# A change to a kernel

A Trainium2 kernel in raw Bass. Each change is traced through the code before it is run; then its result is given, and at the end why.

## The inputs

From the reference program:

~~~python
kernel_name = 'mk_rec_standalone_d1_rec_r8_fe6721'
_drawn_inputs = setup_inputs
def setup_inputs(seed: int=0):
    np.random.seed(seed)
    _w = jnp.asarray
    def _rec_inputs():
        import jax
        import jax.numpy as jnp
        _rk = jax.random.key(seed)
        r_idx = jax.random.randint(jax.random.fold_in(_rk, 1), (512, 16, 20), 0, 12500, jnp.int32)
        return r_idx
    r_idx = _rec_inputs()
    def _L0_rec_setup():
        import jax, jax.numpy as jnp
        import numpy as np
        NUM_TABLES = 16
        VOCAB = 12500
        EMBED_DIM = 64
        MLP_DIMS = [NUM_TABLES * EMBED_DIM, 512, 256, 1]
        key = jax.random.key(seed)
        k_idx, k_emb, *k_mlp = jax.random.split(key, 2 + 2 * (len(MLP_DIMS) - 1))
        idx = jax.random.randint(k_idx, (1024, NUM_TABLES, 20), 0, VOCAB, dtype=jnp.int64 if jax.config.read('jax_enable_x64') else jnp.int32)
        emb = jax.random.normal(k_emb, (NUM_TABLES, VOCAB, EMBED_DIM), dtype=jnp.float32) * 0.01
        Ws, bs = ([], [])
        for i, (d0, d1) in enumerate(zip(MLP_DIMS, MLP_DIMS[1:])):
            Ws.append(jax.random.normal(k_mlp[2 * i], (d0, d1), dtype=jnp.float32) * (1.0 / np.sqrt(d0)))
            bs.append(jax.random.normal(k_mlp[2 * i + 1], (d1,), dtype=jnp.float32) * 0.01)
        return {'idx': idx, 'emb': emb, 'W0': Ws[0], 'b0': bs[0], 'W1': Ws[1], 'b1': bs[1], 'W2': Ws[2], 'b2': bs[2]}
    _L0_rec_all = _L0_rec_setup()
    _L0_rec_in = {k: v for k, v in _L0_rec_all.items() if k in ('emb', 'W0', 'b0', 'W1', 'b1', 'W2', 'b2')}
    del _L0_rec_all
    return {'r_idx': r_idx, 'L0_rec_emb': _L0_rec_in['emb'], 'L0_rec_W0': _L0_rec_in['W0'], 'L0_rec_b0': _L0_rec_in['b0'], 'L0_rec_W1': _L0_rec_in['W1'], 'L0_rec_b1': _L0_rec_in['b1'], 'L0_rec_W2': _L0_rec_in['W2'], 'L0_rec_b2': _L0_rec_in['b2']}
def setup_inputs(seed=0):
    import zlib
    import numpy as np
    out = dict(_drawn_inputs(seed))
    spreads = {}
    factors = {}
    for name, (base, spread) in spreads.items():
        noise = np.random.default_rng([zlib.crc32(name.encode()), seed]).standard_normal(out[name].shape)
        drawn = base * np.exp(spread * noise) if base else spread * noise
        out[name] = jnp.asarray(drawn.astype(out[name].dtype))
    for name, factor in factors.items():
        out[name] = (out[name] * factor).astype(out[name].dtype)
    return out
~~~

## The kernel

This version passes the check below. Lines that stand in the diff are not repeated here, as marked.

~~~python
from contextlib import ExitStack
import concourse.bass as bass
from concourse import mybir
ALU = mybir.AluOpType
ACT = mybir.ActivationFunctionType
F32 = mybir.dt.float32
I32 = mybir.dt.int32
U32 = mybir.dt.uint32
BF16 = mybir.dt.bfloat16
F8E3 = mybir.dt.float8e3
P = 128
F8E3_ONE = 64.0
def embedding_bags_mlp(nc, r_idx, emb, W0, b0, W1, b1, W2, b2, out):
    B, T, J = r_idx.shape
    _, V, D = emb.shape
    H0, H1 = W0.shape[1], W1.shape[1]
    M0, M1 = H0 // P, H1 // P
    BT = B // P
    TD = 10
    TU = TD // 2
    TG = T - TD
    C = TG // 2
    G = C * BT
    JS = J // 2
    SLOT_ROWS = 2 * JS
    CH = -(-V // P)
    CH += CH % 2
    PC = 14
    NP = CH // PC
    F = 3
    Y = -(-B // (4 * F))
    YP = Y + Y % 2
    X = 2 * Y
    BH = F * X
    BS = 5
    STEPS = -(-Y // BS)
    ACT_STEPS = (3, 6)
# ... lines 38 to 49 stand in the diff
    emb_rows = emb.rearrange("t v d -> (t v) d")
    with ExitStack() as ctx:
        def sb(name, shape, dt):
            return ctx.enter_context(nc.sbuf_tensor(name, shape, dt))
        def psum(name):
            return ctx.enter_context(nc.psum_tensor(name, [P, 512], F32))
        def sem(name):
            return ctx.enter_context(nc.semaphore(name))
        counts = [sb(f"counts{hb}", [P, X, CH], I32) for hb in range(2)]
        count_bytes = [c[:].rearrange("p x h -> p (x h)").bitcast(F8E3)
                       .rearrange("p (x h f) -> p x h f", h=CH, f=4) for c in counts]
        values = sb("values", [P, 3, PC * D], F32)
        values_hi = [values[:, k, :].bitcast(BF16).rearrange("p (n w) -> p n w", w=2)[:, :, 1] for k in range(3)]
        rest = sb("rest", [P, 2, PC * D], F32)
        rest_hi = [rest[:, k, :].bitcast(BF16).rearrange("p (n w) -> p n w", w=2)[:, :, 1] for k in range(2)]
        hi_mid = sb("hi_mid", [P, NP, PC, 2, D], BF16)
        lo = sb("lo", [P, NP, PC * D], BF16)
        onehot_q = sb("onehot_q", [P, P, YP], BF16)
        onehot_h = sb("onehot_h", [P, CH, YP], BF16)
        number = sb("number", [P, P, YP], BF16)
        index_q = sb("index_q", [P, TD, 2 * YP], BF16)
        index_h = sb("index_h", [P, TD, 2 * YP], BF16)
        worth = sb("worth", [P, 1], F32)
        part_sum = sb("part_sum", [P, 2, BH], F32)
        dense_sum = sb("dense_sum", [P, TD // 2 * 2 * BH], F32)
        rows = sb("rows", [P, 2, JS, 2 * D], F32)
        slot_sum = sb("slot_sum", [P, 2, 2 * D], F32)
        gathered_sum = sb("gathered_sum", [P, G * P], F32)
        identity = sb("identity", [P, P], F32)
        idx_in = sb("idx_in", [P, BT, T * J], I32)
        idx_rows = sb("idx_rows", [P, G * 2 * SLOT_ROWS], I32)
        idx_now = sb("idx_now", [P, 2, SLOT_ROWS], I32)
        part_no = sb("part_no", [P, 4], I32)
        part_f = sb("part_f", [P, 4], F32)
        bag_no = sb("bag_no", [P, 3, BT], I32)
        bag_f = sb("bag_f", [P, 2, BT], F32)
# ... lines 86 to 108 stand in the diff
        assert (TU + C) * H0 <= X * CH
        hidden = hi_mid[:].rearrange("p k c a d -> p (k c a d)").bitcast(F32)
        h0 = hidden[:, 0:M0 * B].rearrange("p (m b) -> p m b", b=B)
        h1 = hidden[:, M0 * B:(M0 + M1) * B].rearrange("p (m b) -> p m b", b=B)
        assert (M0 + M1) * B <= CH * D
        ps_sum = [psum(f"ps_sum{hb}") for hb in range(2)]
        ps_count = [[psum(f"ps_count{k}_{g}") for g in range(2)] for k in range(2)]
# ... lines 116 to 121 stand in the diff
        zeroed = sem("zeroed")
        identity_made = sem("identity_made")
        pads_zeroed = sem("pads_zeroed")
        gather_idx_made = sem("gather_idx_made")
        idx_copied = sem("idx_copied")
        group_opened = sem("group_opened")
        landed = [sem(f"landed{s}") for s in range(2)]
        slot_summed = sem("slot_summed")
# ... lines 130 to 140 stand in the diff
        worth_made = sem("worth_made")
        piece_landed = [sem(f"piece_landed{k}") for k in range(NP)]
        piece_used = sem("piece_used")
        rest_made = sem("rest_made")
        lo_made = sem("lo_made")
        hi_made = sem("hi_made")
        mid_made = sem("mid_made")
        onehot_h_made = sem("onehot_h_made")
        onehot_h_weighed = sem("onehot_h_weighed")
        onehot_q_made = sem("onehot_q_made")
        counted = sem("counted")
        kept = [sem("kept_act"), sem("kept_dve")]
        half_summed = sem("half_summed")
        part_kept = sem("part_kept")
        half_kept = sem("half_kept")
        pe_gate = sem("pe_gate")
        weights_landed = sem("weights_landed")
        w0_landed = sem("w0_landed")
        h0_summed = sem("h0_summed")
        h0_ready = sem("h0_ready")
        h1_summed = sem("h1_summed")
        h1_ready = sem("h1_ready")
        y_summed = sem("y_summed")
        y_ready = sem("y_ready")
        out_landed = sem("out_landed")
        def table_piece(t, k):
            v = emb_rows[bass.ds(t * V, P * CH), :] if not isinstance(t, int) else emb_rows[t * V:t * V + P * CH, :]
            return v.rearrange("(p h) d -> p (h d)", h=CH)[:, k * PC * D:(k + 1) * PC * D]
        block = ctx.enter_context(nc.Block())
        @block.sync
        def _(sp):
            sp.dma_start(idx_in[:], r_idx.rearrange("(n p) t j -> p n (t j)", p=P)).then_inc(idx_landed, 16)
            def load_piece(t, k):
                if k == 0 and not (isinstance(t, int) and t == 0):
                    for taken in (rest_made, hi_made):
                        sp.wait_ge(taken, NP * t)
                elif k >= 3 or not (isinstance(t, int) and t == 0):
                    for taken in (rest_made, hi_made):
                        sp.wait_ge(taken, NP * t + k - 2)
                sp.dma_start(values[:, k % 3, :], table_piece(t, k)).then_inc(piece_landed[k], 16)
            for k in range(3):
                load_piece(0, k)
            sp.dma_start(w1[:], W1.rearrange("(c p) n -> p c n", p=P)).then_inc(weights_landed, 16)
            with nc.allow_non_contiguous_dma(reason="a few hundred values, once"):
                sp.dma_start(bias0[:], b0.rearrange("(c p) -> p c", p=P)).then_inc(weights_landed, 16)
                sp.dma_start(bias1[:], b1.rearrange("(c p) -> p c", p=P)).then_inc(weights_landed, 16)
                sp.dma_start(w2[:], W2.rearrange("(c p) n -> p (c n)", p=P)).then_inc(weights_landed, 16)
            sp.dma_start(bias2[:], b2.rearrange("(a n) -> a n", a=1)).then_inc(weights_landed, 16)
            for k in range(3, NP):
                load_piece(0, k)
            with sp.Fori(1, TD) as t:
                for k in range(NP):
                    load_piece(t, k)
            sp.wait_ge(half_summed, TD)
            for a in range(2):
                sp.dma_start(w0_dense[a * D:(a + 1) * D, :, :],
                             W0[a * TU * D:(a + 1) * TU * D].rearrange("(t p) n -> p t n", p=D)).then_inc(w0_landed, 16)
            sp.dma_start(w0_gathered, W0[TD * D:T * D].rearrange("(c p) n -> p c n", p=P)).then_inc(w0_landed, 16)
            sp.wait_ge(y_ready, 2)
            sp.dma_start(out.rearrange("(a n) -> a n", a=1), y[:]).then_inc(out_landed, 16)
            sp.wait_ge(out_landed, 16)
        @block.gpsimd
        def _(pool):
            nc.gpsimd.iota(bag_no[:, 0, :], [[P, BT]], base=0, channel_multiplier=1).then_inc(numbers_made, 1)
            nc.gpsimd.iota(part_no[:, 0:1], [[0, 1]], base=0, channel_multiplier=1).then_inc(numbers_made, 1)
            nc.gpsimd.iota(y_no[:], [[Y, 2], [1, YP]], base=0, channel_multiplier=0,
# ... lines 207 to 215 stand in the diff
                                    base=0, pattern=[[-1, P]], channel_multiplier=1).then_inc(identity_made, 1)
            with pool.Fori(0, G) as i:
                for s in range(2):
                    pool.wait_ge(slot_summed, 2 * i + s + 1)
                    pool.wait_ge(idx_copied, 2 * i + s + 1)
                    pool.sem_inc(group_opened, 1)
                    for a in range(2):
                        for j in range(JS):
                            nc.gpsimd.indirect_dma_start(
                                rows[:, s, j, a * D:(a + 1) * D], None, emb_rows,
                                bass.IndirectOffsetOnAxis(
                                    ap=idx_now[:, s, a * JS + j:a * JS + j + 1].bitcast(U32), axis=0),
                            ).then_inc(landed[s], 16)
        @block.vector
        def _(dve):
            def next_indices(g, s):
# ... lines 232 to 294 stand in the diff
                    dve.wait_ge(mid_made, NP * t + k - 1)
                elif not isinstance(t, int) or t > 0:
                    dve.wait_ge(mid_made, NP * t)
                nc.vector.tensor_tensor(rest[:, k % 2, :], values[:, k % 3, :], values_hi[k % 3],
                                        ALU.subtract).then_inc(rest_made, 1)
                dve.wait_ge(rest_made, NP * t + k + 1)
                dve.wait_ge(piece_used, NP * t + k + 1)
                nc.vector.tensor_tensor(lo[:, k, :], rest[:, k % 2, :], rest_hi[k % 2],
                                        ALU.subtract).then_inc(lo_made, 1)
            def sum_slot(g, s):
                dve.wait_ge(landed[s], 16 * SLOT_ROWS * g + 16 * SLOT_ROWS)
                if not isinstance(g, int) or g < G - 1:
                    next_indices(g + 1, s)
                if not isinstance(g, int) or g > 0:
                    dve.wait_ge(bag_summed, g)
                nc.vector.tensor_reduce(slot_sum[:, s, :], rows[:, s, :, :].rearrange("p j e -> p e j"),
                                        axis=mybir.AxisListType.X, op=ALU.add).then_inc(slot_summed, 1)
            def one_hots(t, hb):
                if not (isinstance(t, int) and t == 0 and hb == 0):
                    dve.wait_ge(counted, (2 * t + hb) * STEPS)
                def of(index, n):
                    v = index[:, bass.ds(t, 1), hb * YP:(hb + 1) * YP] if not isinstance(t, int) \
                        else index[:, t:t + 1, hb * YP:(hb + 1) * YP]
                    return v.to_broadcast([P, n, YP])
                nc.vector.tensor_tensor(onehot_h[:], number[:, 0:CH, :], of(index_h, CH),
                                        ALU.is_equal).then_inc(onehot_h_made, 1)
                nc.vector.tensor_tensor(onehot_q[:], number[:], of(index_q, P),
                                        ALU.is_equal).then_inc(onehot_q_made, 1)
            def keep(t, hb, s):
                if s in ACT_STEPS:
                    return
                n = min(BS, Y - s * BS)
                dve.wait_ge(counted, (2 * t + hb) * STEPS + s + 1)
                nc.vector.tensor_copy(counts[hb][:, 2 * s * BS + 1:2 * (s * BS + n):2, :],
                                      ps_count[s % 2][1][:, 0:n * CH].rearrange("p (y h) -> p y h", h=CH)
                                      ).then_inc(kept[1], 1)
            def keep_sum(t, hb, upper):
                dve.wait_ge(part_kept, 2 * t + hb + 1)
                at = (2 * (t - TU * upper) + hb) * BH
                where = slice(D * upper, D * upper + D)
                dst = dense_sum[where, bass.ds(at, BH)] if not isinstance(t, int) else dense_sum[where, at:at + BH]
# ... lines 336 to 358 stand in the diff
                    if s in SPLIT_AFTER[0]:
# ... lines 360 to 366 stand in the diff
                        keep(t + 1, 0, s)
                        if s in SPLIT_AFTER[1]:
# ... lines 369 to 383 stand in the diff
            act.sem_inc(slot_summed, 2)
            act.sem_inc(bag_free, 1)
# ... lines 386 to 405 stand in the diff
            def split(t, k):
                act.wait_ge(piece_landed[k], 16 * t + 16)
                act.wait_ge(piece_used, NP * t + k + 1)
                nc.scalar.activation(hi_mid[:, k, :, 0, :], values_hi[k % 3].rearrange("p (c d) -> p c d", d=D),
                                     ACT.Copy).then_inc(hi_made, 1)
                act.wait_ge(rest_made, NP * t + k + 1)
                nc.scalar.activation(hi_mid[:, k, :, 1, :], rest_hi[k % 2].rearrange("p (c d) -> p c d", d=D),
                                     ACT.Copy).then_inc(mid_made, 1)
            def keep(t, hb, s):
                n = min(BS, Y - s * BS)
                act.wait_ge(counted, (2 * t + hb) * STEPS + s + 1)
                for g in range(2 if s in ACT_STEPS else 1):
                    last = nc.scalar.activation(counts[hb][:, 2 * s * BS + g:2 * (s * BS + n) - 1 + g:2, :],
                                                ps_count[s % 2][g][:, 0:n * CH].rearrange("p (y h) -> p y h", h=CH),
                                                ACT.Copy)
                last.then_inc(kept[0], 1)
            def keep_sum(t, hb):
                if hb == 0:
                    act.wait_ge(half_summed, t + 1)
                else:
                    act.wait_ge(piece_used, NP * t + 2 * NP)
                act.wait_ge(half_kept, 2 * t + hb + 1)
                nc.scalar.activation(part_sum[D:P, hb, :], ps_sum[hb][D:P, 0:BH], ACT.Copy,
                                     scale=F8E3_ONE / J).then_inc(part_kept, 1)
            def keep_bag(g):
                act.wait_ge(bag_summed, g + 1)
                dst = gathered_sum[:, bass.ds(g * P, P)] if not isinstance(g, int) else gathered_sum[:, g * P:(g + 1) * P]
# ... lines 433 to 443 stand in the diff
                    if s in SPLIT_AFTER[0]:
# ... lines 445 to 459 stand in the diff
            table_steps(TD - 1, True)
            def layers(n, b0_, b1_):
                for m in range(M0):
                    act.wait_ge(h0_summed, n * M0 + m + 1)
                    nc.scalar.activation(h0[:, m, b0_:b1_], ps_h0[m][:, b0_:b1_], ACT.Relu,
                                         bias=bias0[:, m:m + 1]).then_inc(h0_ready, 1)
                for m in range(M1):
                    act.wait_ge(h1_summed, n * M1 + m + 1)
                    nc.scalar.activation(h1[:, m, b0_:b1_], ps_sum[m][:, b0_:b1_], ACT.Relu,
                                         bias=bias1[:, m:m + 1]).then_inc(h1_ready, 1)
                act.wait_ge(y_summed, n + 1)
                nc.scalar.activation(y[:, b0_:b1_], ps_y[0:1, b0_:b1_], ACT.Identity, bias=bias2[:]).then_inc(y_ready, 1)
            act.wait_ge(weights_landed, 16 * 5)
            for g in range(TD, G - 1):
                keep_bag(g)
            layers(0, 0, B - P)
            keep_bag(G - 1)
# ... lines 477 to 494 stand in the diff
                    pe.wait_ge(onehot_h_weighed, 2 * t + hb + 1)
                    pe.wait_ge(onehot_q_made, 2 * t + hb + 1)
                if s >= 2:
                    pe.wait_ge(kept[0], (2 * t + hb) * STEPS + s - 1)
                    pe.wait_ge(kept[1], (2 * t + hb) * DVE_STEPS + s - 1 - sum(x <= s - 2 for x in ACT_STEPS))
                for yy in range(n):
                    for g in range(2):
                        last = nc.tensor.matmul(ps_count[s % 2][g][:, yy * CH:(yy + 1) * CH],
                                                onehot_q[64 * g:64 * g + F * J, :, s * BS + yy],
                                                onehot_h[64 * g:64 * g + F * J, :, s * BS + yy],
                                                start=True, stop=True)
                last.then_inc(counted, 1)
            def turn_bags(g):
                pe.wait_ge(slot_summed, 2 * g + 4)
                pe.wait_ge(bag_free, g + 1)
                for s in range(2):
                    last = nc.tensor.matmul(ps_bag[:, 0:P], slot_sum[:, s, :], identity[:],
                                            start=(s == 0), stop=(s == 1))
                last.then_inc(bag_summed, 1)
            def half(t, hb, following):
                for k, steps in zip(kept, (STEPS, DVE_STEPS)):
                    pe.wait_ge(k, (2 * t + hb + 1) * steps)
# ... lines 517 to 522 stand in the diff
                    if hb == 0:
                        for made in (mid_made, lo_made):
                            pe.wait_ge(made, NP * t + k + 1)
                            pe.sem_inc(pe_gate, 1)
                    for c in range(PC):
                        nc.tensor.matmul(ps_sum[hb][:, 0:BH], hi_mid[:, k, c, :, :].rearrange("p a d -> p (a d)"),
                                         count_bytes[hb][:, :, k * PC + c, 0:F],
# ... lines 530 to 536 stand in the diff
                        last = nc.tensor.matmul(ps_sum[hb][odd * D:(odd + 1) * D, 0:BH], lo[:, k, c * D:(c + 1) * D],
                                                count_bytes[hb][:, :, k * PC + c, 0:F],
                                                start=False, stop=(k == NP - 1 and c >= PC - 2))
                    if hb == 1:
# ... lines 541 to 551 stand in the diff
            half(TD - 1, 0, (TD - 1, 1))
            half(TD - 1, 1, None)
            pe.wait_ge(w0_landed, 16 * 3)
            pe.wait_ge(half_kept, 2 * TD + 2)
            for m in range(M0):
                for t in range(TU):
                    nc.tensor.matmul(ps_h0[m][:, 0:B], w0_dense[:, t, m * P:(m + 1) * P],
                                     dense_sum[:, t * 2 * BH:t * 2 * BH + B], start=(t == 0), stop=False)
            def add_group(g):
                c, n = g // BT, g % BT
                pe.wait_ge(bag_free, g + 2)
                for m in range(M0):
                    last = nc.tensor.matmul(ps_h0[m][:, n * P:(n + 1) * P], w0_gathered[:, c, m * P:(m + 1) * P],
                                            gathered_sum[:, g * P:(g + 1) * P], start=False, stop=(g >= G - 2),
                                            skip_group_check=(g == G - 1))
                    if g >= G - 2:
                        last.then_inc(h0_summed, 1)
            def layers(n, b0_, b1_):
                for m in range(M1):
                    for c in range(M0):
                        pe.wait_ge(h0_ready, n * M0 + c + 1)
                        last = nc.tensor.matmul(ps_sum[m][:, b0_:b1_], w1[:, c, m * P:(m + 1) * P],
                                                h0[:, c, b0_:b1_], start=(c == 0), stop=(c == M0 - 1))
                    last.then_inc(h1_summed, 1)
                for c in range(M1):
                    pe.wait_ge(h1_ready, n * M1 + c + 1)
                    last = nc.tensor.matmul(ps_y[0:1, b0_:b1_], w2[:, c:c + 1], h1[:, c, b0_:b1_],
                                            start=(c == 0), stop=(c == M1 - 1))
                last.then_inc(y_summed, 1)
            for g in range(TD):
                add_group(g)
            for g in range(TD, G - 1):
                turn_bags(g)
                add_group(g)
            pe.wait_ge(weights_landed, 16 * 5)
            layers(0, 0, B - P)
            turn_bags(G - 1)
            add_group(G - 1)
            layers(1, B - P, B)
_INS = ["r_idx", "L0_rec_emb", "L0_rec_W0", "L0_rec_b0", "L0_rec_W1", "L0_rec_b1", "L0_rec_W2", "L0_rec_b2"]
def kernel(**inputs):
    import numpy as _np
    import concourse.bacc as _bacc
    from concourse import mybir as _mybir
    from concourse.bass_utils import run_bass_kernel_spmd as _run
    nc = _bacc.Bacc("TRN2", target_bir_lowering=False, num_devices=1)
    arrays, args = {}, []
    for name in _INS:
        a = _np.ascontiguousarray(inputs[name])
        arrays[f"in_{name}"] = a
        args.append(nc.dram_tensor(f"in_{name}", a.shape, _mybir.dt.from_np(a.dtype), kind="ExternalInput").ap())
    n = inputs["r_idx"].shape[0]
    args.append(nc.dram_tensor("out_y", (n,), _mybir.dt.float32, kind="ExternalOutput").ap())
    embedding_bags_mlp(nc, *args)
    r = _run(nc, [arrays], core_ids=[0])
    return r.results[0]["out_y"]
~~~

## The check

Each version is built for the chip and then run in the instruction-level simulator with its race detector on. The run must end, and the outputs must be finite and agree with the reference within bounds. A version can fail by a data race, a semaphore race, a deadlock, NaN or inf, wrong values, a read of memory that it has not written, or a refusal by the build. The simulator fills memory that was never written with NaN and refuses most reads of bytes that still belong to an earlier tile.

## Change 1, to the kernel above

~~~diff
--- before.py
+++ after.py
@@ -38,12 +38,13 @@
     DVE_STEPS = STEPS - len(ACT_STEPS)
     SPLIT_AFTER = ((0, 2, 4, 6), (4, 6))
     assert 2 * D == P and B % P == 0 and TG % 2 == 0 and TD % 2 == 0 and NP * PC == CH and PC % 2 == 0
-    assert J < 32 and F * J <= 60 and BS * CH <= 512 and BH <= 512 and 2 * BH >= B
+    assert J < 32 and F * J <= 60 and BS * CH <= 512 and BH <= 512 and 2 * BH >= B and TU * 2 * YP <= 512
     assert (TD - 1) * V + CH * P <= T * V and V * T < 2 ** 24 and G >= TD
     assert STEPS <= 2 * NP
-    SHIFT = 17
-    MUL = 2 ** SHIFT // CH
-    assert MUL * V < 2 ** 24 and all(v // CH - (v * MUL >> SHIFT) in (0, 1) for v in range(V))
+    TURN_AT = 2
+    R6_DVE = 4
+    QSHIFT = 10
+    assert all(int((v + 0.5) * 2 ** QSHIFT / CH) + r >> QSHIFT == v // CH for v in range(V) for r in (-1, 0, 1, 2))
     R6 = 2 * F
     MUL6, SHIFT6 = 10923, 16
     assert all(b // R6 == b * MUL6 >> SHIFT6 for b in range(B)) and R6 == 6
@@ -86,23 +87,20 @@
         residue = sb("residue", [P, BT, R6], F32)
         y_no = sb("y_no", [P, 2 * YP], F32)
         n_no = sb("n_no", [P, P], F32)
-        choose_y = sb("choose_y", [P, BT, 2 * YP], BF16)
+        choose_y = sb("choose_y", [P, BT, 2 * YP], F32)
         w1 = sb("w1", [P, M0, H1], F32)
         w2 = sb("w2", [P, M1], F32)
         bias0 = sb("bias0", [P, M0], F32)
         bias1 = sb("bias1", [P, M1], F32)
         bias2 = sb("bias2", [1, 1], F32)
         y = sb("y", [1, B], F32)
-        NI = BT * TD * J
-        early = counts[1][:].rearrange("p x h -> p (x h)")
-        int_a, int_b, int_c, int_d = (early[:, k * NI:(k + 1) * NI] for k in range(4))
-        val_q, val_h = (early[:, (4 + k) * NI:(5 + k) * NI].bitcast(F32)
-                        .rearrange("p (n t j) -> p n t j", n=BT, t=TD) for k in range(2))
         NS = BT * TD * P
-        spread_words = counts[0][:].rearrange("p x h -> p (x h)")[:, 0:NS]
-        spread = [spread_words[:, k * NS // 2:(k + 1) * NS // 2].bitcast(BF16)
-                  .rearrange("p (n t c) -> p n t c", n=BT, t=TD) for k in range(2)]
-        assert 6 * NI <= X * CH and NS <= X * CH
+        spread = counts[1][:].rearrange("p x h -> p (x h)").bitcast(F32)[:, 0:NS].rearrange(
+            "p (n t c) -> p n t c", n=BT, t=TD)
+        NI = TU * 2 * YP
+        steps_q = dense_sum[:].bitcast(I32)
+        int_a, int_q = steps_q[:, 0:NI], steps_q[:, NI:2 * NI]
+        assert NS <= X * CH and 2 * NI <= TU * 2 * BH
         late = counts[0][:].rearrange("p x h -> p (x h)").bitcast(F32)
         w0_dense = late[:, 0:TU * H0].rearrange("p (t n) -> p t n", n=H0)
         w0_gathered = late[:, TU * H0:(TU + C) * H0].rearrange("p (c n) -> p c n", n=H0)
@@ -116,6 +114,7 @@
         ps_bag = psum("ps_bag")
         ps_y = psum("ps_y")
         ps_h0 = [ps_count[0][0], ps_count[0][1], ps_count[1][0], ps_count[1][1]]
+        INDEX_PARTS = ((0, 1, ps_y), (1, 1 + TU, ps_bag), (1 + TU, TD, ps_sum[1]))
         assert M0 == 4 and M1 == 2
         idx_landed = sem("idx_landed")
         numbers_made = sem("numbers_made")
@@ -130,11 +129,10 @@
         bag_summed = sem("bag_summed")
         bag_free = sem("bag_free")
         dve_step = sem("dve_step")
-        qh_made = sem("qh_made")
         choice_made = sem("choice_made")
-        spread_q_made = sem("spread_q_made")
-        spread_h_made = sem("spread_h_made")
+        spread_made = sem("spread_made")
         turned = sem("turned")
+        q_made = sem("q_made")
         index_q_made = sem("index_q_made")
         index_h_made = sem("index_h_made")
         number_made = sem("number_made")
@@ -207,9 +205,8 @@
                            allow_small_or_imprecise_dtypes=True).then_inc(numbers_made, 1)
             nc.gpsimd.iota(n_no[:], [[1, P]], base=0, channel_multiplier=0,
                            allow_small_or_imprecise_dtypes=True).then_inc(numbers_made, 1)
-            for k in range(2):
-                for g in range(2):
-                    nc.gpsimd.memset(spread[k][:, :, :, 64 * g + F * J:64 * g + 64], 0.0).then_inc(pads_zeroed, 1)
+            for g in range(2):
+                nc.gpsimd.memset(spread[:, :, :, 64 * g + F * J:64 * g + 64], 0.0).then_inc(pads_zeroed, 1)
             nc.gpsimd.memset(identity[:], 0.0).then_inc(zeroed, 1)
             pool.wait_ge(zeroed, 1)
             nc.gpsimd.affine_select(out=identity[:], in_=identity[:], compare_op=ALU.not_equal, fill=1.0,
@@ -232,63 +229,64 @@
                 at = (2 * g + s) * SLOT_ROWS
                 src = idx_rows[:, bass.ds(at, SLOT_ROWS)] if not isinstance(g, int) else idx_rows[:, at:at + SLOT_ROWS]
                 nc.vector.tensor_copy(idx_now[:, s, :], src).then_inc(idx_copied, 1)
-            dve.wait_ge(idx_landed, 16)
-            gi = idx_rows[:].rearrange("p (c n s a j) -> p c n s a j", c=C, n=BT, s=2, a=2)
-            for t in range(TG):
-                nc.vector.tensor_scalar(
-                    gi[:, t // 2, :, :, t % 2, :],
-                    idx_in[:, :, (TD + t) * J:(TD + t + 1) * J].rearrange("p n (s j) -> p n s j", s=2),
-                    float((TD + t) * V), None, ALU.add).then_inc(gather_idx_made, 1)
-                if t == 1:
-                    dve.wait_ge(gather_idx_made, 2)
-                    for s in range(2):
-                        next_indices(0, s)
-            dense = idx_in[:, :, 0:TD * J]
-            a3, b3, c3, d3 = (x.rearrange("p (n i) -> p n i", n=BT) for x in (int_a, int_b, int_c, int_d))
-            nc.vector.tensor_scalar(a3, dense, float(MUL), None, ALU.mult).then_inc(dve_step, 1)
-            dve.wait_ge(dve_step, 1)
-            nc.vector.tensor_scalar(b3, a3, SHIFT, None, ALU.logical_shift_right).then_inc(dve_step, 1)
-            dve.wait_ge(dve_step, 2)
-            nc.vector.scalar_tensor_tensor(out=c3, in0=b3, scalar=float(-CH), in1=dense,
-                                           op0=ALU.mult, op1=ALU.add).then_inc(dve_step, 1)
-            dve.wait_ge(dve_step, 3)
-            nc.vector.tensor_scalar(d3, c3, float(CH), None, ALU.is_ge).then_inc(dve_step, 1)
-            dve.wait_ge(dve_step, 4)
-            flat_q, flat_h = (x.rearrange("p n t j -> p (n t j)") for x in (val_q, val_h))
-            nc.vector.scalar_tensor_tensor(out=flat_h, in0=int_d, scalar=float(-CH), in1=int_c,
-                                           op0=ALU.mult, op1=ALU.add).then_inc(qh_made, 1)
-            nc.vector.tensor_tensor(flat_q, int_b, int_d, ALU.add).then_inc(qh_made, 1)
             dve.wait_ge(numbers_made, 4)
             nc.vector.tensor_scalar(bag_no[:, 1, :], bag_no[:, 0, :], float(MUL6), None, ALU.mult).then_inc(dve_step, 1)
-            dve.wait_ge(dve_step, 5)
+            dve.wait_ge(dve_step, 1)
             nc.vector.tensor_scalar(bag_no[:, 2, :], bag_no[:, 1, :], SHIFT6, None,
                                     ALU.logical_shift_right).then_inc(dve_step, 1)
-            dve.wait_ge(dve_step, 6)
+            dve.wait_ge(dve_step, 2)
             nc.vector.tensor_copy(bag_f[:, 0, :], bag_no[:, 2, :]).then_inc(dve_step, 1)
             nc.vector.scalar_tensor_tensor(out=bag_f[:, 1, :], in0=bag_no[:, 2, :], scalar=float(-R6),
                                            in1=bag_no[:, 0, :], op0=ALU.mult, op1=ALU.add).then_inc(dve_step, 1)
-            dve.wait_ge(dve_step, 8)
+            dve.wait_ge(dve_step, 4)
             for r in range(R6):
                 nc.vector.tensor_scalar(residue[:, :, r], bag_f[:, 1, :], float(r), None,
                                         ALU.is_equal).then_inc(choice_made, 1)
             for n in range(BT):
                 nc.vector.tensor_scalar(choose_y[:, n, :], y_no[:], bag_f[:, 0, n:n + 1], None,
                                         ALU.is_equal).then_inc(choice_made, 1)
-            dve.wait_ge(qh_made, 2)
+            gi = idx_rows[:].rearrange("p (c n s a j) -> p c n s a j", c=C, n=BT, s=2, a=2)
+            def gather_indices(t):
+                nc.vector.tensor_scalar(
+                    gi[:, t // 2, :, :, t % 2, :],
+                    idx_in[:, :, (TD + t) * J:(TD + t + 1) * J].rearrange("p n (s j) -> p n s j", s=2),
+                    float((TD + t) * V), None, ALU.add).then_inc(gather_idx_made, 1)
+            dve.wait_ge(idx_landed, 16)
+            gather_indices(0)
+            gather_indices(1)
+            dve.wait_ge(gather_idx_made, 2)
+            next_indices(0, 0)
+            next_indices(0, 1)
             dve.wait_ge(choice_made, R6 + BT)
             for n in range(BT):
-                for r in range(R6):
+                for r in range(R6_DVE):
                     c = 64 * (r // F) + J * (r % F)
-                    nc.vector.tensor_scalar(spread[0][:, n, :, c:c + J], val_q[:, n, :, :], residue[:, n, r:r + 1],
-                                            None, ALU.mult).then_inc(spread_q_made, 1)
+                    nc.vector.tensor_scalar(spread[:, n, :, c:c + J],
+                                            idx_in[:, n, 0:TD * J].rearrange("p (t j) -> p t j", t=TD),
+                                            residue[:, n, r:r + 1], None, ALU.mult).then_inc(spread_made, 1)
             nc.vector.tensor_scalar(part_no[:, 1:2], part_no[:, 0:1], 63, None, ALU.bitwise_and).then_inc(dve_step, 1)
-            dve.wait_ge(dve_step, 9)
+            dve.wait_ge(dve_step, 5)
             for f in (1, 2):
                 nc.vector.tensor_scalar(part_f[:, f:f + 1], part_no[:, 1:2], float(J * f), float(256 ** f - 256 ** (f - 1)),
                                         ALU.is_ge, ALU.mult).then_inc(dve_step, 1)
-            dve.wait_ge(dve_step, 11)
+            dve.wait_ge(dve_step, 7)
             nc.vector.scalar_tensor_tensor(out=worth[:], in0=part_f[:, 1:2], scalar=1.0, in1=part_f[:, 2:3],
                                            op0=ALU.add, op1=ALU.add).then_inc(worth_made, 1)
+            def find_qh(i):
+                t0, t1, bank = INDEX_PARTS[i]
+                n = (t1 - t0) * 2 * YP
+                v = bank[:, 0:n]
+                dve.wait_ge(turned, i + 1)
+                if i > 0:
+                    dve.wait_ge(index_q_made, i)
+                nc.vector.tensor_scalar(int_a[:, 0:n], v, 0.5, 2.0 ** QSHIFT / CH, ALU.add, ALU.mult).then_inc(dve_step, 1)
+                dve.wait_ge(dve_step, 8 + i)
+                nc.vector.tensor_scalar(int_q[:, 0:n], int_a[:, 0:n], QSHIFT, None,
+                                        ALU.logical_shift_right).then_inc(q_made, 1)
+                dve.wait_ge(q_made, i + 1)
+                nc.vector.scalar_tensor_tensor(out=index_h[:, t0:t1, :].rearrange("p t y -> p (t y)"),
+                                               in0=int_q[:, 0:n], scalar=float(-CH), in1=v,
+                                               op0=ALU.mult, op1=ALU.add).then_inc(index_h_made, 1)
             def split(t, k):
                 dve.wait_ge(piece_landed[k], 16 * t + 16)
                 if k >= 2:
@@ -336,23 +334,25 @@
                 nc.vector.scalar_tensor_tensor(out=dst, in0=ps_sum[hb][0:D, 0:BH], scalar=F8E3_ONE / J,
                                                in1=part_sum[D:P, hb, :], op0=ALU.mult, op1=ALU.add
                                                ).then_inc(half_kept, 1)
-            dve.wait_ge(turned, 2)
-            for k in range(2):
-                nc.vector.tensor_copy(index_q[:, k * TD // 2:(k + 1) * TD // 2, :],
-                                      ps_count[0][k][:, 0:TD * YP].rearrange("p (t y) -> p t y", y=2 * YP)
-                                      ).then_inc(index_q_made, 1)
-            dve.wait_ge(index_q_made, 2)
-            dve.wait_ge(index_h_made, 2)
-            dve.wait_ge(number_made, 1)
-            dve.wait_ge(gather_idx_made, TG)
+            find_qh(0)
+            dve.wait_ge(index_h_made, 1)
+            dve.wait_ge(index_q_made, 1)
+            dve.wait_ge(number_made, 2)
             one_hots(0, 0)
-            for k in range(3):
-                split(0, k)
+            for t in range(2, TG):
+                gather_indices(t)
+            split(0, 0)
             for s in range(STEPS):
                 keep(0, 0, s)
             one_hots(0, 1)
+            dve.wait_ge(gather_idx_made, TG)
             sum_slot(0, 0)
-            sum_slot(0, 1)
+            split(0, 1)
+            split(0, 2)
+            find_qh(1)
+            find_qh(2)
+            dve.wait_ge(index_h_made, 3)
+            dve.wait_ge(index_q_made, 3)
             def table_steps(t, upper, last):
                 for s in range(STEPS):
                     keep(t, 1, s)
@@ -360,7 +360,7 @@
                         split(t, 3 + SPLIT_AFTER[0].index(s))
                 if not last:
                     one_hots(t + 1, 0)
-                sum_slot(t + 1, 0)
+                sum_slot(t, 1)
                 keep_sum(t, 0, upper)
                 if not last:
                     for s in range(STEPS):
@@ -369,15 +369,16 @@
                             split(t + 1, SPLIT_AFTER[1].index(s))
                     one_hots(t + 1, 1)
                     split(t + 1, 2)
-                sum_slot(t + 1, 1)
+                sum_slot(t + 1, 0)
                 keep_sum(t, 1, upper)
             with dve.Fori(0, TU) as t:
                 table_steps(t, 0, False)
             with dve.Fori(TU, TD - 1) as t:
                 table_steps(t, 1, False)
             table_steps(TD - 1, 1, True)
-            for g in range(TD + 1, G):
-                sum_slot(g, 0)
+            for g in range(TD, G):
+                if g > TD:
+                    sum_slot(g, 0)
                 sum_slot(g, 1)
         @block.scalar
         def _(act):
@@ -386,20 +387,26 @@
             act.sem_inc(half_kept, 2)
             act.sem_inc(piece_used, NP)
             act.wait_ge(numbers_made, 4)
-            nc.scalar.activation(number[:], n_no[:].rearrange("p (n a) -> p n a", a=1).to_broadcast([P, P, YP]),
-                                 ACT.Copy).then_inc(number_made, 1)
-            act.wait_ge(qh_made, 2)
+            def numbers(n0, n1):
+                nc.scalar.activation(number[:, n0:n1, :],
+                                     n_no[:, n0:n1].rearrange("p (n a) -> p n a", a=1).to_broadcast([P, n1 - n0, YP]),
+                                     ACT.Copy).then_inc(number_made, 1)
+            numbers(0, P // 2)
+            act.wait_ge(idx_landed, 16)
             act.wait_ge(choice_made, R6 + BT)
             for n in range(BT):
-                for r in range(R6):
+                for r in range(R6_DVE, R6):
                     c = 64 * (r // F) + J * (r % F)
-                    nc.scalar.activation(spread[1][:, n, :, c:c + J], val_h[:, n, :, :], ACT.Copy,
-                                         scale=residue[:, n, r:r + 1]).then_inc(spread_h_made, 1)
-            act.wait_ge(turned, 4)
-            for k in range(2):
-                nc.scalar.activation(index_h[:, k * TD // 2:(k + 1) * TD // 2, :],
-                                     ps_count[1][k][:, 0:TD * YP].rearrange("p (t y) -> p t y", y=2 * YP),
-                                     ACT.Copy).then_inc(index_h_made, 1)
+                    nc.scalar.activation(spread[:, n, :, c:c + J],
+                                         idx_in[:, n, 0:TD * J].rearrange("p (t j) -> p t j", t=TD), ACT.Copy,
+                                         scale=residue[:, n, r:r + 1]).then_inc(spread_made, 1)
+            numbers(P // 2, P)
+            def keep_q(i):
+                t0, t1, _ = INDEX_PARTS[i]
+                act.wait_ge(q_made, i + 1)
+                nc.scalar.activation(index_q[:, t0:t1, :].rearrange("p t y -> p (t y)"),
+                                     int_q[:, 0:(t1 - t0) * 2 * YP], ACT.Copy).then_inc(index_q_made, 1)
+            keep_q(0)
             def weigh(t, hb):
                 act.wait_ge(onehot_h_made, 2 * t + hb + 1)
                 nc.scalar.activation(onehot_h[:], onehot_h[:], ACT.Copy, scale=worth[:, 0:1]).then_inc(onehot_h_weighed, 1)
@@ -433,11 +440,14 @@
                 nc.scalar.activation(dst, ps_bag[:, 0:P], ACT.Copy, scale=1.0 / J).then_inc(bag_free, 1)
             act.wait_ge(worth_made, 1)
             weigh(0, 0)
-            for k in range(3):
-                split(0, k)
+            split(0, 0)
             for s in range(STEPS):
                 keep(0, 0, s)
             weigh(0, 1)
+            split(0, 1)
+            split(0, 2)
+            keep_q(1)
+            keep_q(2)
             def table_steps(t, last):
                 for s in range(STEPS):
                     keep(t, 1, s)
@@ -445,15 +455,17 @@
                         split(t, 3 + SPLIT_AFTER[0].index(s))
                 if not last:
                     weigh(t + 1, 0)
-                keep_bag(t)
                 keep_sum(t, 0)
                 if not last:
                     for s in range(STEPS):
                         keep(t + 1, 0, s)
                         if s in SPLIT_AFTER[1]:
                             split(t + 1, SPLIT_AFTER[1].index(s))
+                    keep_bag(t)
                     weigh(t + 1, 1)
                     split(t + 1, 2)
+                else:
+                    keep_bag(t)
                 keep_sum(t, 1)
             with act.Fori(0, TD - 1) as t:
                 table_steps(t, False)
@@ -477,18 +489,19 @@
             layers(1, B - P, B)
         @block.tensor
         def _(pe):
-            for kind, made in ((0, spread_q_made), (1, spread_h_made)):
-                pe.wait_ge(pads_zeroed, 4)
-                pe.wait_ge(choice_made, R6 + BT)
-                pe.wait_ge(made, BT * R6)
-                for t in range(TD):
-                    bank = ps_count[kind][t // (TD // 2)]
-                    at = t % (TD // 2) * 2 * YP
+            def turn_indices(i):
+                t0, t1, bank = INDEX_PARTS[i]
+                for t in range(t0, t1):
+                    at = (t - t0) * 2 * YP
                     for n in range(BT):
-                        last = nc.tensor.matmul(bank[:, at:at + 2 * YP], spread[kind][:, n, t, :], choose_y[:, n, :],
+                        last = nc.tensor.matmul(bank[:, at:at + 2 * YP], spread[:, n, t, :], choose_y[:, n, :],
                                                 start=(n == 0), stop=(n == BT - 1))
-                    if t % (TD // 2) == TD // 2 - 1:
-                        last.then_inc(turned, 1)
+                last.then_inc(turned, 1)
+            pe.wait_ge(pads_zeroed, 2)
+            pe.wait_ge(choice_made, R6 + BT)
+            pe.wait_ge(spread_made, BT * R6)
+            turn_indices(0)
+            turn_indices(1)
             def count(t, hb, s):
                 n = min(BS, Y - s * BS)
                 if s == 0:
@@ -517,6 +530,9 @@
                     pe.sem_inc(pe_gate, 1)
                 pe.wait_ge(half_kept, 2 * t + hb + 1)
                 pe.sem_inc(pe_gate, 1)
+                if hb == 1:
+                    pe.wait_ge(index_h_made, len(INDEX_PARTS))
+                    pe.sem_inc(pe_gate, 1)
                 for k in range(NP):
                     if following is not None and 2 * k < STEPS:
                         count(*following, 2 * k)
@@ -530,7 +546,7 @@
                                          start=(k == 0 and c == 0), stop=False)
                     if following is not None and 2 * k + 1 < STEPS:
                         count(*following, 2 * k + 1)
-                    if hb == 0 and k == NP - 2:
+                    if hb == 1 and k == TURN_AT:
                         turn_bags(t)
                     for c in range(PC):
                         odd = c % 2
@@ -541,11 +557,10 @@
                         last.then_inc(piece_used, 1)
                     elif k == NP - 1:
                         last.then_inc(half_summed, 1)
-            pe.wait_ge(index_q_made, 2)
-            pe.wait_ge(index_h_made, 2)
             pe.wait_ge(identity_made, 1)
             for s in range(STEPS):
                 count(0, 0, s)
+            turn_indices(2)
             with pe.Fori(0, TD - 1) as t:
                 half(t, 0, (t, 1))
                 half(t, 1, (t + 1, 0))
~~~

### Trace

1. Hunks in order.
 - Constants: new assert `TU * 2 * YP <= 512`; `TURN_AT = 2`, `R6_DVE = 4`, `QSHIFT = 10` replace `SHIFT`, `MUL`.
 - Buffers: `choose_y` to F32; `spread` becomes one fp32 view of `counts[1]`; `int_a`, `int_q` overlay `dense_sum`.
 - `INDEX_PARTS` over `ps_y`, `ps_bag`, `ps_sum[1]`; semaphores `spread_made`, `q_made`.
 - Pool: two pad memsets.
 - DVE: setup reordered, `find_qh`, slot sums shifted.
 - ACT: `numbers` in halves, part of the spread, `keep_q`, `keep_bag` later.
 - PE: `turn_indices`, new gate on `index_h_made`, `turn_bags` moved to hb 1, k 2.

2. Constants: CH=98, NP=7, Y=43, YP=44, BH=258, STEPS=9, BT=4, G=12. The assert gives 5*88=440 <= 512. `NS`=4*10*128=5120 <= 86*98=8428. `2 * NI`=880 <= 2580. Quotient assert: v=98k gives 1024k+5, minus 1 still k; v=98k+97 gives 1024k+1018, plus 2 still k. It holds for rounding or truncation.

3. Space: `choose_y` grows by 704 bytes. The buffers sum to about 203,800 bytes per partition (counts 67,424, hi_mid 25,088, lo 12,544, one-hots and number 31,152, and the rest) against about 212,800. There is room.

4. Is `spread` fully written before PE reads it? Columns start at 0, 20, 40, 64, 84, 104, each 20 wide; the memsets fill 60..63 and 124..127. DVE writes r 0..3 (16 increments), ACT r 4..5 (8). PE waits for `spread_made` >= 24, the whole total, so no subset can meet it, and `pads_zeroed` >= 2. ACT waits `idx_landed` and `choice_made` 10 before its share. Covered.

5. Values: each (row, y) picks one bag, value up to 12499 times 1.0 in fp32, against fp32 `choose_y`, so the matmul dtypes agree. Absent bags give index 0. `int_a` peaks near 130,606. `index_h` = v - 98q lies in 0..97 and q in 0..127, both exact in bf16. Only one input of the `scalar_tensor_tensor` is in PSUM. ACT reads int32 from SBUF; the Trainium skill gives fp32 compute inside that engine and names no bar to an integer input there.

6. Do the step counts on `dve_step` agree? 1, 2, then 3 and 4, wait 4; 5, wait 5; 6 and 7, wait 7. `find_qh(i)` raises it to 8+i and waits 8+i. Exact.

7. Scratch reuse. `find_qh(i)` overwrites `int_q` after `index_q_made` >= i, so ACT has read part i-1. DVE's own earlier read precedes in the same queue, and between them stands the wait on the next `dve_step`. `int_a` of part i-1 was read before `q_made` i was awaited. `keep_sum(0, 0)` overwrites `dense_sum` from column 0; before it DVE waits `index_q_made` 3 and `index_h_made` 3. Both closed.

8. `counts[1]` holds `spread` while `turn_indices(2)` still reads it, after count(0,0,*). Could a count write land first? keep(0,0,s) writes only `counts[0]`. The first write to `counts[1]` is keep(0,1,0), needing `counted` >= 10, raised by a matmul behind `turn_indices(2)`; the Trainium skill's TensorE page says matmuls complete in program order. In addition DVE has awaited `turned` 3, and ACT `q_made` 3. Ordered twice.

9. Banks. Part 0 uses 88 columns of `ps_y`, part 1 440 of `ps_bag`, part 2 352 of `ps_sum[1]`. Each t group finishes before the next start flag; per the Trainium skill's PSUM page that flag clears bits, not data. Reuse: `turn_bags(0)` writes `ps_bag` and half(0,1) writes `ps_sum[1]`, both behind `pe.wait_ge(index_h_made, len(INDEX_PARTS))` at the head of half(0,1). That increment follows DVE's last read of each bank. half(0,0) touches `ps_sum[0]` and count banks only, so DVE's late reads share no bank with it.

10. Which index rows are read early? one_hots(0,0) and (0,1) use t=0, made by part 0, awaited with `number_made` 2. one_hots(1,0) comes in table_steps(0), after both index waits of 3.

11. Prologue as a cycle hunt. PE: parts 0, 1, counts (0,0), part 2, half(0,0), half(0,1). DVE: find 0, one-hots, split 0, keeps, one-hots, sum (0,0), splits 1, 2, find 1, find 2. ACT: keep_q(0), weigh, split 0, keeps, weigh, splits 1, 2, keep_q(1), keep_q(2). DVE split 2 needs `mid_made` 1, given by ACT split 0. find 2 needs `turned` 3, given once the (0,0) counts have been kept. No arrow points backward. Loads of pieces 3 and up need `rest_made` and `hi_made` from 1, which advance.

12. Gathers. `next_indices(0, s)` follows `gather_idx_made` 2 and needs only c=0, made by t=0 and 1. sum_slot(0,0) copies group 1 behind the wait for TG. Later sequence is (0,1),(1,0)...(9,1),(10,0),(10,1),(11,0),(11,1): with (0,0), 24 sums, each once, same order as Pool's. Pool's wait at i=1, s=0 is `slot_summed` 3 = 2 initial plus sum(0,0).

13. Steady trip t=4. turn_bags(4) in half(4,1) waits `slot_summed` 12, reached by sum_slot(4,1), placed before keep_sum(4,0) on DVE, and `bag_free` 5, reached by keep_bag(3) in ACT's previous trip. By k=2 counts (5,0) 0..5 are issued; they need keeps through step 3, which precede keep_bag(4) on ACT and sum_slot(5,0) on DVE. sum_slot(5,0) waits `bag_summed` 5, from this turn. Splits (5,0) and (5,1) need pieces 0 and 1, used before the turn. Trip t=0 needs `bag_free` 1, preset.

14. Last trip: half(9,1,None) turns bag 9; it needs `slot_summed` 22 from sum_slot(9,1). ACT's `else` keeps bag 9, then 10 and 11 follow. DVE's sum(10,0) waits `bag_summed` 10, met at k=2. `slot_sum` reuse always has the previous group's turn behind it. PE's add groups keep their `bag_free` waits.

15. Weighing: no fault stands. The riskiest new accesses are `spread` in `counts[1]`, read after counting starts, and the PSUM banks borrowed for indices; the first closes by `counted` and `turned`, the second by the `index_h_made` wait of 3. The residual doubt is operand acceptance of mixed int32/fp32 forms. The forecast is a pass.

Verdict before the run: it passes the check (chance of passing: 88 in 100).

### Result

The version passed the check.

## Why change 1 passed

A near version failed with a data race:

~~~text
PsumBankConflict: PSUM bank conflict (core 0): DVE READ(ps_bag) and the earlier PE WRITE(ps_bag) both use PSUM bank 6, partitions 0-31, and nothing orders them: the earlier instruction is PE instruction #13 and engine DVE is only synchronized with PE instructions through #4.
Prior Instruction I-1280 :  PE Matmult out=[dt.float32@ps_bag_set+264:[[512, 128], [1, 88]]] in=[dt.float32@choose_y_set:[[352, 128], [1, 88]], dt.float32@counts0_set+384:[[8428, 128], [1, 128]]] start_tensor_calc=True stop_tensor_calc=False tile_size=(128, 128) tile_position=(0, 0) 
[cut]
~~~

From that version to this one (the hunks that bear on the fault; 4 others are left out):

~~~diff
--- before.py
+++ after.py
@@ -96,5 +96,5 @@
         y = sb("y", [1, B], F32)
         NS = BT * TD * P
-        spread = counts[0][:].rearrange("p x h -> p (x h)").bitcast(F32)[:, 0:NS].rearrange(
+        spread = counts[1][:].rearrange("p x h -> p (x h)").bitcast(F32)[:, 0:NS].rearrange(
             "p (n t c) -> p n t c", n=BT, t=TD)
         NI = TU * 2 * YP
@@ -115,5 +115,5 @@
         ps_y = psum("ps_y")
         ps_h0 = [ps_count[0][0], ps_count[0][1], ps_count[1][0], ps_count[1][1]]
-        ps_index = [ps_bag, ps_y]
+        INDEX_PARTS = ((0, 1, ps_y), (1, 1 + TU, ps_bag), (1 + TU, TD, ps_sum[1]))
         assert M0 == 4 and M1 == 2
         idx_landed = sem("idx_landed")
@@ -273,8 +273,8 @@
             nc.vector.scalar_tensor_tensor(out=worth[:], in0=part_f[:, 1:2], scalar=1.0, in1=part_f[:, 2:3],
                                            op0=ALU.add, op1=ALU.add).then_inc(worth_made, 1)
-            def find_qh(t0, t1, i):
+            def find_qh(i):
+                t0, t1, bank = INDEX_PARTS[i]
                 n = (t1 - t0) * 2 * YP
-                at = t0 % TU * 2 * YP
-                v = ps_index[t0 // TU][:, at:at + n]
+                v = bank[:, 0:n]
                 dve.wait_ge(turned, i + 1)
                 if i > 0:
@@ -489,9 +490,10 @@
         @block.tensor
         def _(pe):
-            def turn_indices(t0, t1):
+            def turn_indices(i):
+                t0, t1, bank = INDEX_PARTS[i]
                 for t in range(t0, t1):
-                    at = t % TU * 2 * YP
+                    at = (t - t0) * 2 * YP
                     for n in range(BT):
-                        last = nc.tensor.matmul(ps_index[t // TU][:, at:at + 2 * YP], spread[:, n, t, :], choose_y[:, n, :],
+                        last = nc.tensor.matmul(bank[:, at:at + 2 * YP], spread[:, n, t, :], choose_y[:, n, :],
                                                 start=(n == 0), stop=(n == BT - 1))
                 last.then_inc(turned, 1)
@@ -499,7 +501,6 @@
             pe.wait_ge(choice_made, R6 + BT)
             pe.wait_ge(spread_made, BT * R6)
-            turn_indices(0, 1)
-            turn_indices(1, TU)
-            turn_indices(TU, TD)
+            turn_indices(0)
+            turn_indices(1)
             def count(t, hb, s):
                 n = min(BS, Y - s * BS)
@@ -530,4 +531,7 @@
                 pe.wait_ge(half_kept, 2 * t + hb + 1)
                 pe.sem_inc(pe_gate, 1)
+                if hb == 1:
+                    pe.wait_ge(index_h_made, len(INDEX_PARTS))
+                    pe.sem_inc(pe_gate, 1)
                 for k in range(NP):
                     if following is not None and 2 * k < STEPS:
@@ -557,4 +561,5 @@
             for s in range(STEPS):
                 count(0, 0, s)
+            turn_indices(2)
             with pe.Fori(0, TD - 1) as t:
                 half(t, 0, (t, 1))
~~~

It holds because index turning now overlaps DVE and ACT work, yet no bank is read for one part while PE writes another. The place most easily broken is `turn_indices(1)`, which PE issues straight after part 0 while `find_qh(0)` waits only `dve.wait_ge(turned, i + 1)`.

`INDEX_PARTS` puts part 0 alone in `ps_y`, part 1 in `ps_bag` and part 2 in `ps_sum[1]`. In the near version `ps_index[t // TU]` put parts 0 and 1 both in `ps_bag`. The message fits. PE #13 writes `ps_bag` at +264, which is 3 × 88, so t = 3, n = 0. DVE is synchronized only through #4, the last of part 0's four matmuls. The DVE read is likely the first one in part 0's `find_qh`. The columns are disjoint, but the Trainium skill's PSUM page keeps engines apart by bank and quadrant, not by address.

Two companion lines matter. `dve.wait_ge(turned, i + 1)` orders each read after its own part. `pe.wait_ge(index_h_made, len(INDEX_PARTS))` keeps `turn_bags(0)` and half(0,1) off `ps_bag` and `ps_sum[1]` until DVE has read them. As `turn_indices(2)` now follows count(0,0), `spread` moved to `counts[1]`, since keep(0,0) fills `counts[0]`. What dropping either companion would do is not run.

On a chip. No chip run of this version is shown, and a pass in the simulator leaves that open.

The trace in hindsight. The forecast was right. Step 9 decided it: 88, 440 and 352 columns in three banks, with the gate before half(0,1); step 8 closed the `counts[1]` reuse. Recounted: 203,816 bytes in step 3, 24 spread increments in step 4, `counted` 10 in step 8, `slot_summed` 12 in step 13 and 22 in step 14. 

One gap: step 9 lists the banks but never tests part 0's DVE read against PE's writes for part 1, the very pair of the near version's failure. The result settles the doubt in step 15 about mixed int32 and fp32 operands, as far as build and simulator go.

To carry over. When a kernel splits PSUM work into parts so that PE runs on while DVE reads an earlier part, check by bank and quadrant, not by columns, that each part PE may issue before that read ends lies in another bank (or at least another quadrant). Check also that each borrowed bank's next user waits for the last read.
